# A change to a kernel

A Trainium2 kernel in Tile for eight cores. Each change is traced through the code before it is run; then its result is given, and at the end why.

## The inputs

From the reference program:

~~~python
kernel_name = 'mk_vit_tower_postln_d1_tok_img1024_r4_1adfb1'
~~~

The reference program's inputs, by name, type and shape, before any split over the cores:

~~~text
x: bfloat16 [64, 3, 96, 96]
L0_tok_ln1_g: bfloat16 [768]
L0_tok_ln1_b: bfloat16 [768]
L0_tok_W_proj: bfloat16 [768, 256]
L0_tok_b_proj: bfloat16 [256]
L0_tok_ln2_g: bfloat16 [256]
L0_tok_ln2_b: bfloat16 [256]
L0_tok_cls_token: bfloat16 [1, 1, 256]
L0_tok_pos_emb: bfloat16 [1, 37, 256]
L0_attn_Wq: bfloat16 [256, 256]
L0_attn_bq: bfloat16 [256]
L0_attn_Wk: bfloat16 [256, 256]
L0_attn_bk: bfloat16 [256]
L0_attn_Wv: bfloat16 [256, 256]
L0_attn_bv: bfloat16 [256]
L0_attn_Wo: bfloat16 [256, 256]
L0_attn_bo: bfloat16 [256]
L0_ffn_W_qkv: bfloat16 [256, 768]
L0_ffn_b_qkv: bfloat16 [768]
L0_ffn_W_gate: bfloat16 [256, 8]
L0_ffn_b_gate: bfloat16 [8]
L0_ffn_W_experts: bfloat16 [8, 256, 256]
L0_ffn_b_experts: bfloat16 [8, 256]
~~~

## The kernel

This version passes the check below.

~~~python
import numpy as np
import ml_dtypes
import concourse.bass as bass
import concourse.tile as tile
from concourse import mybir
BF = mybir.dt.bfloat16
F32 = mybir.dt.float32
ALU = mybir.AluOpType
ACT = mybir.ActivationFunctionType
AX = mybir.AxisListType
NWARM = 6
LAG = 5.0
def input_shard_spec():
    return {"x": (("core_a", "core_b", "hbm"), None, None, None)}
def _consts():
    c = np.zeros((128, 128 + 5 * 74 + 2), np.float32)
    for p in range(128):
        c[p, 498 + (p // 16) % 2] = 1.0
    c[:, :128] = np.eye(128)
    for u, base in enumerate((0, 64)):
        for j in range(37):
            c[base + j, 128 + (2 * u) * 74 + j] = 1.0
            c[base + j, 128 + (2 * u + 1) * 74 + 37 + j] = 1.0
    for j in range(74):
        c[j % 37, 128 + 4 * 74 + j] = 1.0
        c[37 + (j % 37 == 0), 128 + 4 * 74 + j] = 1.0
    return c.astype(ml_dtypes.bfloat16)
def kernel(tc, ins, outs):
    nc = tc.nc
    out = outs[0]
    V, S, P, T, Y = nc.vector, nc.scalar, nc.gpsimd, nc.tensor, nc.sync
    cst_d = nc.inline_tensor(_consts(), "cst_tab")
    from contextlib import ExitStack
    es = ExitStack()
    with es:
        W = es.enter_context(tc.sbuf_pool(name="wts", bufs=1))
        wk = es.enter_context(tc.sbuf_pool(name="work", bufs=2))
        ps = es.enter_context(tc.psum_pool(name="ps", bufs=4))
        def bank(q):
            return ps.tile([128, 512], F32, name=f"ps{q}", tag=f"ps{q}", bufs=(3, 3, 1)[q])
        X3 = W.tile([72, 2, 1536], BF, name="X3")
        Wr = W.tile([128, 2, 3, 256], BF, name="Wr")
        g1 = W.tile([128, 6], BF, name="g1")
        b1 = W.tile([128, 6], BF, name="b1")
        cst = W.tile([128, 128 + 372], BF, name="cst")
        x = ins["x"]
        ones = W.tile([128, 128], BF, name="ones")
        V.memset(ones[:], 1.0)
        warm = W.tile([128, 512], BF, name="warm")
        V.memset(warm[:], 0.0)
        wb = bank(1)
        for _ in range(NWARM):
            T.matmul(wb[:], ones[:], warm[:], start=True, stop=True)
        GB = W.tile([128, 6, 96], BF, name="GB")
        V.memset(GB[:], 0.0)
        xv = x[:, :, :, :].rearrange("(q b) c (h ph) w -> q (b c h) (ph w)", q=2, ph=16)
        Y.dma_start(out=X3[:, 0, :], in_=xv[0])
        S.dma_start(out=cst[:], in_=cst_d[:, :])
        S.dma_start(out=Wr[:].rearrange("p f c e -> p f (c e)"),
                    in_=ins["L0_tok_W_proj"][:, :].rearrange("(f p c) e -> p f (c e)", f=2, c=3))
        S.preload_act_table_set("natural_log_exp_and_others")
        Y.dma_start(out=g1[:].rearrange("p (f c) -> p f c", f=2),
                    in_=ins["L0_tok_ln1_g"][:].rearrange("(f p c) -> p f c", f=2, c=3), allow_slow_non_contiguous=True)
        Y.dma_start(out=X3[:, 1, :], in_=xv[1])
        Y.dma_start(out=b1[:].rearrange("p (f c) -> p f c", f=2),
                    in_=ins["L0_tok_ln1_b"][:].rearrange("(f p c) -> p f c", f=2, c=3), allow_slow_non_contiguous=True)
        ident = cst[:, 0:128]
        sel = [cst[:, 128 + 74 * i:128 + 74 * (i + 1)] for i in range(4)]
        araw = []
        for n in ("Wq", "Wk", "Wv", "Wo"):
            t = W.tile([128, 2, 256], BF, name="raw" + n)
            Y.dma_start(out=t[:], in_=ins["L0_attn_" + n][:, :].rearrange("(o p) i -> p o i", p=128))
            araw.append(t)
        ROWS = W.tile([128, 4, 256], BF, name="ROWS")
        V.memset(ROWS[:], 0.0)
        bprow, bqrow, bq2row, borow = [ROWS[:, i, :] for i in range(4)]
        bgrow = W.tile([128, 8], BF, name="bgrow")
        V.memset(bgrow[:], 0.0)
        BE = W.tile([128, 256], BF, name="BE")
        V.memset(BE[:], 0.0)
        GPr = W.tile([39, 512], BF, name="GPr")
        V.memset(GPr[:], 0.0)
        P.dma_start(out=bprow[0:1], in_=ins["L0_tok_b_proj"][:].unsqueeze(0))
        P.dma_start(out=GPr[37:38, 0:256], in_=ins["L0_tok_ln2_g"][:].unsqueeze(0))
        P.dma_start(out=GPr[0:37, 256:512], in_=ins["L0_tok_pos_emb"][0])
        P.dma_start(out=GPr[37:38, 256:512], in_=ins["L0_tok_ln2_b"][:].unsqueeze(0))
        P.dma_start(out=GPr[38:39, 256:512], in_=ins["L0_tok_cls_token"][0])
        Y.dma_start(out=bqrow[0:1], in_=ins["L0_attn_bq"][:].unsqueeze(0))
        Y.dma_start(out=borow[0:1], in_=ins["L0_attn_bo"][:].unsqueeze(0))
        bvc = W.tile([128, 2], BF, name="bvc")
        Y.dma_start(out=bvc[:], in_=ins["L0_attn_bv"][:].rearrange("(o p) -> p o", p=128), allow_slow_non_contiguous=True)
        Wf = W.tile([128, 2, 768], BF, name="Wf")
        Y.dma_start(out=Wf[:], in_=ins["L0_ffn_W_qkv"][:, :].rearrange("(o p) i -> p o i", p=128))
        Y.dma_start(out=bq2row[0:1], in_=ins["L0_ffn_b_qkv"][0:256].unsqueeze(0))
        Wg = W.tile([128, 2, 8], BF, name="Wg")
        Y.dma_start(out=Wg[:], in_=ins["L0_ffn_W_gate"][:, :].rearrange("(o p) i -> p o i", p=128), allow_slow_non_contiguous=True)
        Y.dma_start(out=bgrow[0:1], in_=ins["L0_ffn_b_gate"][:].unsqueeze(0))
        Y.dma_start(out=BE[0:8, :], in_=ins["L0_ffn_b_experts"][:, :])
        Y.dma_start(out=BE[8:9, :], in_=ins["L0_ffn_b_qkv"][512:768].unsqueeze(0))
        We = W.tile([128, 8, 2, 256], BF, name="We")
        for e in range(0, 8, 2):
            Y.dma_start(out=We[:, e:e + 2].rearrange("p e o f -> p (e o) f"),
                        in_=ins["L0_ffn_W_experts"][e:e + 2].rearrange("e (o p) f -> p (e o) f", p=128))
        XT = [W.tile([128, 6, 2, 74], BF, name=f"XT{q}") for q in range(2)]
        for q in range(2):
            V.memset(XT[q][:, :, :, 0:74:37], 0.0)
        eps5 = W.tile([128, 1], F32, name="eps5")
        V.memset(eps5[:], 1e-5)
        R = W.tile([96, 4, 74], BF, name="R")
        P.memset(R[64:96], 1.0)
        e32 = W.tile([96, 96], BF, name="e32")
        P.memset(e32[:], 0.0)
        P.memset(e32[0:1, 32:33], 1.0)
        e32c = W.tile([96, 1], BF, name="e32c")
        P.memset(e32c[:], 0.0)
        P.memset(e32c[32:33, :], 1.0)
        g1f = W.tile([128, 6], F32, name="g1f")
        mask = W.tile([128, 2], F32, name="mask")
        P.tensor_copy(mask[:], cst[:, 498:500])
        Wr6 = Wr[:].rearrange("p f c e -> p (f c) e")
        vps, epsvs = [None, None], [None, None]
        Wp = W.tile([128, 6, 256], BF, name="Wp")
        CB = W.tile([96, 256], BF, name="CB")
        Xw = [W.tile([72, 6, 256], BF, name=f"Xw{q}") for q in range(2)]
        SQ = [W.tile([128, 6, 148], BF, name=f"sq{q}") for q in range(2)]
        XF = [t[:].rearrange("p j u t -> p j (u t)") for t in XT]
        def x_windows(q):
            V.tensor_copy(Xw[q][:].rearrange("p w (a r) -> p w a r", a=16), X3[:, q, :].rearrange("p (a w r) -> p w a r", a=16, w=6))
        def x_transpose(q):
            tiles = []
            for f in range(2):
                t = bank(q)
                tb = t[:, 0:216].bitcast(BF)
                for w in range(6):
                    T.transpose(tb[:, w * 72:(w + 1) * 72], Xw[q][:, w, f * 128:(f + 1) * 128], ident[0:72, 0:72])
                tiles.append(tb)
            return tiles
        def x_evac(q, tiles):
            for f in range(2):
                src_ = tiles[f].rearrange("p (w b c h) -> p c b h w", w=6, b=4, c=3)
                dst_ = XT[q][:, 3 * f:3 * f + 3].rearrange("p c u (b t) -> p c (u b) t", b=2)[:, :, :, 1:37].rearrange("p c b (h w) -> p c b h w", w=6)
                (V.tensor_copy, S.copy)[f](dst_, src_)
            xa, sa = XF[q], SQ[q]
            V.tensor_tensor(sa[:, 0:3], xa[:, 0:3], xa[:, 0:3], op=ALU.mult)
            S.square(sa[:, 3:6], xa[:, 3:6])
        def x_sums(q):
            sp = bank(q)
            for k in range(2):
                for j in range(6):
                    T.matmul(sp[0:64, k * 148:(k + 1) * 148], ones[:, 0:64], (XF[q], SQ[q])[k][:, j, :],
                             start=(j == 0), stop=(j == 5))
            return sp
        def x_stats(q, sp):
            Rq = R[:, 2 * q:2 * q + 2, :].rearrange("p a b -> p (a b)")
            m2 = wk.tile([64, 148], F32, name="m2")
            S.activation(m2[:], sp[0:64, 0:148], ACT.Square, scale=1.0 / 768)
            V.tensor_scalar(Rq[0:32], sp[0:32, 0:148], 1.0 / 768, None, op0=ALU.mult)
            var = wk.tile([64, 148], F32, name="var")
            V.scalar_tensor_tensor(var[:], sp[0:64, 148:296], 1.0 / 768, m2[:], op0=ALU.mult, op1=ALU.subtract)
            lnv = wk.tile([64, 148], F32, name="lnv")
            S.activation(lnv[32:64], var[32:64], ACT.Ln, bias=eps5[32:64])
            S.activation(Rq[32:64], lnv[32:64], ACT.Exp, scale=0.5)
        def x_proj(q):
            vps[q] = [bank(q)[0:74, 0:256] for _ in range(2)]
            for pr in range(2):
                for j in range(6):
                    T.matmul(vps[q][pr], XT[q][:, j, pr, :], Wp[:, j, :], start=(j == 0), stop=False)
        def x_bias(q):
            for pr in range(2):
                T.matmul(vps[q][pr], R[:, 2 * q + pr, :], CB[:], start=False, stop=True)
            stp = bank(q)
            for u in range(2):
                T.matmul(stp[0:74, u:u + 1], R[:, 2 * q + u, :], e32c[:], start=True, stop=True)
            epsv = wk.tile([74, 2], F32, name="epsv")
            S.activation(epsv[:], stp[0:74, 0:2], ACT.Square, scale=float(np.sqrt(1e-5)))
            epsvs[q] = epsv
        WqT = W.tile([128, 2, 256], BF, name="WqT")
        WkT = W.tile([128, 2, 256], BF, name="WkT")
        WvT = W.tile([128, 2, 256], BF, name="WvT")
        WoT = W.tile([128, 2, 256], BF, name="WoT")
        GP = W.tile([74, 512], BF, name="GP")
        G2, PB = GP[:, 0:256], GP[:, 256:512]
        boB = W.tile([74, 256], BF, name="boB")
        bvb = W.tile([128, 2, 74], BF, name="bvb")
        P.tensor_copy(bvb[:], bvc[:].unsqueeze(2).broadcast_to([128, 2, 74]))
        ones2 = W.tile([128, 148], BF, name="ones2")
        P.memset(ones2[:], 1.0)
        def prep_w(wi, q):
            pt = bank(q)
            ptb = pt[:, 0:256].bitcast(BF).rearrange("p (i o) -> p i o", i=2)
            for it in range(2):
                for o in range(2):
                    T.transpose(ptb[:, it, o * 128:(o + 1) * 128], araw[wi][:, o, it * 128:(it + 1) * 128], ident)
            S.copy([WqT, WkT, WvT, WoT][wi][:], ptb)
        def prep_gp(q):
            gp = bank(q)
            T.matmul(gp[0:74, :], cst[0:39, 424:498], GPr[:], start=True, stop=True)
            S.copy(GP[:], gp[0:74, :])
        def prep_bo(q):
            pb = bank(q)
            for it in range(2):
                T.matmul(pb[0:74, 0:256], bvb[:, it, :], WoT[:, it, :], start=(it == 0), stop=False)
            T.matmul(pb[0:74, 0:256], ones[:, 0:74], borow[:], start=False, stop=True)
            S.copy(boB[:], pb[0:74, 0:256])
        ET = mybir.EngineType
        class LN:
            def __init__(self, dst, src, eps):
                self.dst, self.src, self.eps = dst, src, eps
            def stats(self):
                st = wk.tile([74, 2, 6], F32, name="st", bufs=4)
                self.mv = wk.tile([74, 2, 2], F32, name="mv", bufs=4)
                for u in range(2):
                    V.bn_stats(st[:, u], self.src[u])
                for u in range(2):
                    V.bn_aggr(self.mv[:, u], st[:, u])
            def rstd(self):
                mv = self.mv
                l = wk.tile([74, 2], F32, name="l", bufs=4)
                self.rs = rs = wk.tile([74, 2], F32, name="rs", bufs=4)
                if self.eps is None:
                    S.activation(l[:], mv[:, :, 1], ACT.Ln, bias=eps5[0:74])
                else:
                    V.tensor_tensor(l[:], mv[:, :, 1], self.eps, op=ALU.add)
                    S.activation(l[:], l[:], ACT.Ln)
                S.activation(rs[:], l[:], ACT.Exp, scale=-0.5)
            def apply(self):
                rs, mv = self.rs, self.mv
                nm = wk.tile([74, 1], F32, name="nmr", bufs=4)
                V.scalar_tensor_tensor(nm[:], mv[:, 1, 0:1], -1.0, rs[:, 1:2], op0=ALU.mult, op1=ALU.mult)
                V.tensor_scalar(self.dst[0], self.src[0], mv[:, 0, 0:1], rs[:, 0:1], op0=ALU.subtract, op1=ALU.mult)
                S.activation(self.dst[1], self.src[1], ACT.Identity, scale=rs[:, 1:2], bias=nm[:])
        def transpose_to(dst, src, q):
            t = bank(q)
            tb = t[:, 0:148].bitcast(BF).rearrange("p (u f q) -> p u f q", u=2, f=2)
            for u in range(2):
                for ft in range(2):
                    T.transpose(tb[:, u, ft, :], src[:, u, ft * 128:(ft + 1) * 128], ident[0:74, 0:74])
            S.copy(dst, tb)
        h_tm = W.tile([74, 4, 256], BF, name="h_tm")
        hres = W.tile([74, 4, 256], BF, name="hres")
        hT = W.tile([128, 4, 2, 74], BF, name="hT")
        h2 = W.tile([74, 4, 256], BF, name="h2")
        h2T = W.tile([128, 4, 2, 74], BF, name="h2T")
        fin = [W.tile([74, 256 + 8 * (i == 3)], BF, name=f"fin{i}") for i in range(4)]
        P.memset(fin[3][:, 256:264], 0.0)
        RZ = [W.tile([128, 2, 2, 16], F32, name=f"RZ{q}") for q in range(2)]
        PAD = 32
        half1 = W.tile([128, 101], BF, name="half1")
        P.memset(half1[:], 0.0)
        P.memset(half1[0:37, 0:64], 1.0)
        P.memset(half1[64:101, 64:101], 1.0)
        def order(later, earlier):
            tc.add_manual_dep(later.ins, earlier.ins.name, mybir.DependencyInfo(mybir.DependencyClass.NoSync, mybir.DependencyReason.DATA), reason="psum bank")
        class Attn:
            def __init__(self, li, xT, wq, wk_, wv, bq):
                self.li, self.xT, self.wq, self.wk, self.wv, self.bq = li, xT, wq, wk_, wv, bq
                self.V = W.tile([128, 4, 16, 17], BF, name=f"V{li}")
                P.memset(self.V[:, :, :, 16:17], 1.0)
                self.Pt = []
                for q in range(2):
                    t = W.tile([128, 1184 + PAD], BF, name=f"Pt{li}{q}")
                    P.memset(t[:, 1184:], 1.0)
                    self.Pt.append(t)
                self.QK = [W.tile([128, 6, 2, 74], BF, name=f"QK{li}{q}") for q in range(2)]
                self.A = [[W.tile([128, 256], BF, name=f"A{li}{q}{a}") for a in range(2)] for q in range(2)]
                self.sb, self.bk = [None, None], [None, None]
            def qk(self, q):
                xq, QK = self.xT[:, 2 * q:2 * q + 2], self.QK[q]
                t = bank(q)
                for ft in range(2):
                    for it in range(2):
                        T.matmul(t[:, ft * 148:(ft + 1) * 148].rearrange("p (u c) -> p u c", u=2), self.wk[:, it, ft * 128:(ft + 1) * 128],
                                 xq[:, :, it, :], start=(it == 0), stop=(it == 1))
                S.copy(QK[:, 2:6:3].rearrange("p s u c -> p s (u c)"), t[:, 0:296].rearrange("p (s c) -> p s c", s=2))
                tq = []
                for ft in range(2):
                    o_ = bank(q)[:, 0:148]
                    tq.append(o_)
                    T.matmul(o_, self.bq[:, ft * 128:(ft + 1) * 128], ones2[:], start=True, stop=False)
                    for it in range(2):
                        T.matmul(o_.rearrange("p (u c) -> p u c", u=2), self.wq[:, it, ft * 128:(ft + 1) * 128], xq[:, :, it, :], start=False, stop=(it == 1))
                for ft, par in ((0, 0), (1, 1), (1, 0), (0, 1)):
                    o_ = QK[:, 3 * ft + par].rearrange("p u c -> p (u c)")
                    if par == 0:
                        V.tensor_scalar(o_, tq[ft], mask[:, 0:1], None, op0=ALU.mult)
                    else:
                        S.mul(o_, tq[ft], mask[:, 1:2])
            def v(self, q):
                xq = self.xT[:, 2 * q:2 * q + 2]
                t = bank(2)
                for u in range(2):
                    for it in range(2):
                        T.matmul(t[0:64, u * 256:(u + 1) * 256], xq[:, u, it, 0:64], self.wv[:, it, :], start=(it == 0), stop=(it == 1))
                    for it in range(2):
                        T.matmul(t[64:101, u * 256:(u + 1) * 256], xq[:, u, it, 37:74], self.wv[:, it, :], start=(it == 0), stop=(it == 1))
                V.tensor_copy(self.V[0:101, 2 * q:2 * q + 2, :, 0:16], t[0:101].rearrange("p (u h d) -> p u h d", u=2, h=16))
            @staticmethod
            def place(i, u, ft):
                return (i, (u * 2 + ft) * 74) if i < 3 else (ft, 296 + u * 74)
            def score(self, q, i, u, ft, D):
                sb, QK, last = self.sb[q], self.QK[q], D is None
                r = slice(32 * i, 32 * i + 32)
                b_, o_ = self.place(i, u, ft)
                c = slice(o_, o_ + 74)
                d = slice((u * 2 + ft) * 74, (u * 2 + ft) * 74 + 74)
                mm = []
                mm.append(T.matmul(sb[b_][0:64, c], QK[r, 3 * ft + 2, u, 0:64],
                                   QK[r, 3 * ft:3 * ft + 2, u, 0:37], start=True, stop=last, tile_position=(32 * i, 0)))
                if not last:
                    mm.append(T.matmul(sb[b_][0:64, c], half1[:, 0:64], D[i][:, d], start=False, stop=True, tile_position=(0, 0)))
                mm.append(T.matmul(sb[b_][64:101, c], QK[r, 3 * ft + 2, u, 37:74],
                                   QK[r, 3 * ft:3 * ft + 2, u, 37:74], start=True, stop=last, tile_position=(32 * i, 64)))
                if not last:
                    mm.append(T.matmul(sb[b_][64:101, c], half1[:, 64:101], D[i][:, d], start=False, stop=True, tile_position=(0, 64)))
                return mm
            def scores(self, q, D=None):
                sb = self.sb[q] = [bank(q) for _ in range(3)]
                first = []
                for ft in range(2):
                    for u in range(2):
                        for i in range(3):
                            first += self.score(q, i, u, ft, D)
                for p_ in first[:-1]:
                    order(first[-1], p_)
                seen = wk.tile([128, 1], F32, name="seen")
                rd = V.tensor_copy(seen[64:65], sb[2][64:65, 295:296])
                for ft in range(2):
                    for u in range(2):
                        for s_ in self.score(q, 3, u, ft, D):
                            tc.add_manual_dep(s_.ins, rd.ins.name, mybir.DependencyInfo(mybir.DependencyClass.Sync, mybir.DependencyReason.DATA), reason="psum bank")
            def exps(self, q):
                for b_ in (2, 0, 1):
                    n = 444 if b_ < 2 else 296
                    S.activation(self.Pt[q][0:101, b_ * 444:b_ * 444 + n], self.sb[q][b_][0:101, 0:n], ACT.Exp, scale=0.25)
            def row_max(self, q):
                QK, D = self.QK[q], []
                idq = wk.tile([128, 37], BF, name="idq", bufs=1)
                V.tensor_tensor(idq[:], ident[:, 0:37], ident[:, 64:101], op=ALU.add)
                for i in range(4):
                    r = slice(32 * i, 32 * i + 32)
                    t = bank(q)
                    for g in range(8):
                        u, ft, par = g // 4, (g // 2) % 2, g % 2
                        T.matmul(t[0:64, g * 37:(g + 1) * 37], QK[r, 3 * ft + par, u, 0:64],
                                 QK[r, 3 * ft + 2, u, 0:37], start=True, stop=True, tile_position=(32 * i, 0))
                        T.matmul(t[64:101, g * 37:(g + 1) * 37], QK[r, 3 * ft + par, u, 37:74],
                                 QK[r, 3 * ft + 2, u, 37:74], start=True, stop=True, tile_position=(32 * i, 64))
                    mx = wk.tile([128, 8], F32, name="mx")
                    V.tensor_reduce(mx[0:101], t[0:101, 0:296].rearrange("p (g k) -> p g k", g=8), axis=AX.X, op=ALU.max)
                    V.tensor_scalar(mx[0:101], mx[0:101], -1.0, None, op0=ALU.mult)
                    d = wk.tile([128, 296], BF, name=f"D{i}", bufs=1)
                    P.memset(d[:], 0.0)
                    V.tensor_tensor(d[0:101].rearrange("p (g k) -> p g k", g=8), mx[0:101].unsqueeze(2).broadcast_to([101, 8, 37]),
                                    idq[0:101].unsqueeze(1).broadcast_to([101, 8, 37]), op=ALU.mult)
                    D.append(d)
                return D
            def pv(self, q):
                Pt = self.Pt[q]
                bk = self.bk[q] = [bank(q), bank(q)]
                for i in range(4):
                    for ft in range(2):
                        for par in range(2):
                            h = 8 * ft + 2 * i + par
                            for ab in range(2):
                                for u in range(2):
                                    kb, M = 64 * ab, (64, 37)[u]
                                    b_, o_ = self.place(i, u, ft)
                                    off = b_ * 444 + o_ + par * 37
                                    T.matmul(bk[ab][64 * u:64 * u + M, h * 17:h * 17 + 17], Pt[kb:kb + 37, off:off + M],
                                             self.V[kb:kb + 37, 2 * q + u, h, :], start=True, stop=True, tile_position=(kb, 64 * u))
            def norm(self, q):
                for ab in range(2):
                    ov = self.bk[q][ab][:, 0:272].rearrange("p (h d) -> p h d", h=16)
                    rz = RZ[q][0:101, self.li, ab]
                    V.reciprocal(rz, ov[0:101, :, 16])
                    V.tensor_tensor(self.A[q][ab][0:101, :].rearrange("p (h d) -> p h d", h=16), ov[0:101, :, 0:16],
                                    rz.unsqueeze(2).broadcast_to([101, 16, 16]), op=ALU.mult)
        at1 = Attn(0, hT, WqT, WkT, WvT, bqrow)
        at2 = Attn(1, h2T, Wf[:, :, 0:256], Wf[:, :, 256:512], Wf[:, :, 512:768], bq2row)
        Cs = [W.tile([74, 2, 128], BF, name=f"C{q}") for q in range(2)]
        for q in range(2):
            P.memset(Cs[q][:], 0.0)
            P.memset(Cs[q][:, :, 8:9], 1.0)
        class Stream:
            def __init__(self, q):
                self.q = q
                self.sl = slice(2 * q, 2 * q + 2)
                self.aT = W.tile([128, 2, 2, 74], BF, name=f"aT{q}")
                self.zn = W.tile([74, 2, 256], BF, name=f"zn{q}")
                self.xs = W.tile([128, 8, 2, 148], BF, name=f"xs{q}")
                self.Cb = W.tile([128, 9, 148], BF, name=f"Cb{q}")
            def e_stats(self):
                self.ln = LN([self.zn[:, 0], self.zn[:, 1]], vps[self.q], epsvs[self.q][:])
                self.ln.stats()
            def ln_rstd(self):
                self.ln.rstd()
            def ln_apply(self):
                self.ln.apply()
            def e_h(self):
                zn, hq = self.zn, h_tm[:, self.sl, :]
                V.tensor_tensor(zn[:], zn[:], G2.unsqueeze(1).broadcast_to([74, 2, 256]), op=ALU.mult)
                V.tensor_tensor(hq, zn[:], PB.unsqueeze(1).broadcast_to([74, 2, 256]), op=ALU.add)
            def e_res(self):
                hq = h_tm[:, self.sl, :]
                P.tensor_tensor(hres[:, self.sl, :], hq, boB[:].unsqueeze(1).broadcast_to([74, 2, 256]), op=ALU.add)
            def e_T(self):
                transpose_to(hT[:, self.sl], h_tm[:, self.sl, :], self.q)
            def sel_T(self):
                q, A = self.q, at1.A[self.q]
                t = bank(q)
                tv = t[:, 0:296].rearrange("p (u f q) -> p u f q", u=2, f=2)
                for u in range(2):
                    for ft in range(2):
                        for ab in range(2):
                            T.matmul(tv[:, u, ft, :], A[ab][0:101, ft * 128:(ft + 1) * 128], sel[2 * u + ab][0:101], start=(ab == 0), stop=(ab == 1))
                S.copy(self.aT[:], tv)
            def res(self):
                self.r_ = [bank(self.q)[0:74, 0:256] for _ in range(2)]
                for u in range(2):
                    T.matmul(self.r_[u], ident[0:74, 0:74], hres[:, 2 * self.q + u, :], start=True, stop=False)
            def wo(self):
                for u in range(2):
                    for it in range(2):
                        T.matmul(self.r_[u], self.aT[:, u, it, :], WoT[:, it, :], start=False, stop=(it == 1))
                self.ln = LN([h2[:, 2 * self.q + u, :] for u in range(2)], self.r_, None)
            def ln_stats(self):
                self.ln.stats()
            def h2_T(self):
                transpose_to(h2T[:, self.sl], h2[:, self.sl, :], self.q)
            def g_logits(self):
                q = self.q
                lg = bank(2)
                self.lv = lg[0:74, 0:16].rearrange("p (u e) -> p u e", u=2)
                for u in range(2):
                    for it in range(2):
                        T.matmul(self.lv[:, u], h2T[:, 2 * q + u, it, :], Wg[:, it, :], start=(it == 0), stop=False)
                    T.matmul(self.lv[:, u], ones[:, 0:74], bgrow[:], start=False, stop=True)
            def g_soft(self):
                lv = self.lv
                m8 = wk.tile([74, 2, 8], F32, name="m8")
                nm = wk.tile([74, 2], F32, name="nm")
                ex = wk.tile([74, 2, 8], F32, name="ex")
                sm = wk.tile([74, 2], F32, name="sm")
                em = wk.tile([74, 2, 8], F32, name="em")
                for u in range(2):
                    V.max(m8[:, u], lv[:, u])
                V.tensor_scalar(nm[:], m8[:, :, 0], -1.0, None, op0=ALU.mult)
                for u in range(2):
                    S.activation(ex[:, u], lv[:, u], ACT.Exp, bias=nm[:, u:u + 1], accum_out=sm[:, u:u + 1])
                self.m8, self.ex, self.sm, self.em = m8, ex, sm, em
            def g_comb(self):
                lv, m8, ex, sm, em = self.lv, self.m8, self.ex, self.sm, self.em
                V.reciprocal(sm[:], sm[:])
                for u in range(2):
                    V.scalar_tensor_tensor(em[:, u], lv[:, u], m8[:, u, 1:2], ex[:, u], op0=ALU.is_ge, op1=ALU.mult)
                for u in range(2):
                    V.tensor_scalar(Cs[self.q][:, u, 0:8], em[:, u], sm[:, u:u + 1], None, op0=ALU.mult)
            def g_bcast(self, half):
                C, e0, n = Cs[self.q], 4 * half, 4 + half
                cbp = bank(2)[:, 0:n * 74].bitcast(BF)
                for k in range(n):
                    for u in range(2):
                        e = e0 + k
                        w_ = C[:, u, e:e + 1].broadcast_to([74, 128]) if e < 8 else C[:, u]
                        T.transpose(cbp[:, (2 * k + u) * 74:(2 * k + u + 1) * 74], w_, ident[0:74, 0:74])
                S.copy(self.Cb[:, e0:e0 + n], cbp.rearrange("p (e c) -> p e c", c=148))
            def g_xs(self, half):
                es = slice(4 * half, 4 * half + 4)
                for ft in range(2):
                    V.tensor_tensor(self.xs[:, es, ft].rearrange("p e (u t) -> p e u t", u=2), self.Cb[:, es].rearrange("p e (u t) -> p e u t", u=2),
                                    h2T[:, self.sl, ft].unsqueeze(1).broadcast_to([128, 4, 2, 74]), op=ALU.mult)
            def check(self):
                q = self.q
                rz = RZ[q][0:101].rearrange("p l a h -> p (l a h)")
                big = wk.tile([128, 64], F32, name="big")
                bad = wk.tile([128, 64], BF, name="bad")
                P.tensor_scalar(big[0:101], rz, 1e-30, 1e30, op0=ALU.is_lt, op1=ALU.mult)
                P.tensor_tensor(bad[0:101], big[0:101], rz, op=ALU.add)
                t = bank(q)
                T.matmul(t[0:74, 0:64], ones[0:101, 0:74], bad[0:101], start=True, stop=True)
                m = wk.tile([74, 8], F32, name="m")
                V.max(m[:], t[0:74, 0:64])
                V.tensor_scalar(fin[3][:, 256 + q:257 + q], m[:, 0:1], 1e20, None, op0=ALU.is_ge)
            def again(self):
                self.safe(at1)
                self.res()
                self.sel_T()
                self.wo()
                self.ln_stats()
                self.ln_rstd()
                self.ln_apply()
                self.h2_T()
                self.safe(at2)
                self.g_logits()
                self.g_soft()
                self.g_comb()
                for u in range(2):
                    self.g_bcast(u)
                    self.g_xs(u)
                self.moe(0)
                self.moe(1)
                self.moe_sum()
                self.o_T()
                self.ln_stats()
                self.ln_rstd()
                self.ln_apply()
            def safe(self, a):
                q = self.q
                a.qk(q)
                a.v(q)
                D = a.row_max(q)
                a.scores(q, D)
                a.exps(q)
                a.pv(q)
                a.norm(q)
            def moe(self, half):
                q = self.q
                if half == 0:
                    self.fm = bank(q)
                fm = self.fm
                if half == 1:
                    for ft in range(2):
                        fs = slice(ft * 128, (ft + 1) * 128)
                        T.matmul(fm[:, ft * 148:(ft + 1) * 148], BE[:, fs], self.Cb[:, 8, :], start=False, stop=False)
                for e in range(4 * half, 4 * half + 4):
                    for it in range(2):
                        for ft in range(2):
                            fs = slice(ft * 128, (ft + 1) * 128)
                            T.matmul(fm[:, ft * 148:(ft + 1) * 148], We[:, e, it, fs], self.xs[:, e, it, :], start=(e + it + ft == 0), stop=False)
            def moe_sum(self):
                q, fm = self.q, self.fm
                self.xo = wk.tile([128, 2, 2, 74], BF, name="xo")
                for u in range(2):
                    for ft in range(2):
                        fs = slice(ft * 128, (ft + 1) * 128)
                        for ab in range(2):
                            T.matmul(fm[:, (ft * 2 + u) * 74:(ft * 2 + u + 1) * 74], at2.A[q][ab][0:101, fs], sel[2 * u + ab][0:101],
                                     start=False, stop=(u + ft + ab == 3))
                V.tensor_tensor(self.xo[:], fm[:, 0:296].rearrange("p (f u t) -> p f u t", f=2, u=2), h2T[:, self.sl].rearrange("p u f t -> p f u t"), op=ALU.add)
            def o_T(self):
                rb = [bank(self.q)[0:74, 0:128].bitcast(BF) for _ in range(2)]
                for u in range(2):
                    for ft in range(2):
                        T.transpose(rb[u][:, ft * 128:(ft + 1) * 128], self.xo[:, ft, u, :], ident)
                self.ln = LN([fin[2 * self.q + u][:, 0:256] for u in range(2)], rb, None)
        every = [W.tile([74, 8, 256 + 8 * (i == 3)], BF, name=f"every{i}") for i in range(4)]
        ov = out[:, :, :].rearrange("(r a two) t e -> a (two t) r e", r=8, two=2)
        def gather(q):
            mine = range(2 * q, 2 * q + 2)
            with tc.collective(replica_groups=[list(range(8))], shared_outs=[every[i][:] for i in mine], sems=2) as cc:
                inc = [cc.remote_dma_broadcast_einops(every[i][:], fin[i][:], remote_sem=cc.sems[i % 2], repeat="R p f -> S p R f") for i in mine]
                for i in mine:
                    cc.wait_inc(cc.sems[i % 2], inc[i % 2], acquire=[every[i][:]])
            for i in mine:
                (Y, (Y, S)[q])[i % 2].dma_start(out=ov[i], in_=every[i][:, :, 0:256])
        st = [Stream(q) for q in range(2)]
        def steps(q, t):
            s = st[q]
            L = []
            def add(dt, fn, *a):
                L.append((t + dt, q, fn, a))
            add(0.0, s.e_stats)
            add(1.0, s.ln_rstd)
            add(1.7, s.ln_apply)
            add(2.4, s.e_h)
            add(3.2, s.e_T)
            for a, b in ((at1, 4.1), (at2, 14.4)):
                add(b, a.qk, q)
                add(b + 0.7, a.v, q)
                add(b + 1.5, a.scores, q)
                add(b + 2.4, a.exps, q)
                add(b + 3.0, a.pv, q)
                add(b + 4.4, a.norm, q)
            add(5.5, s.e_res)
            add(8.4, s.res)
            add(9.5, s.sel_T)
            add(10.4, s.wo)
            add(11.2, s.ln_stats)
            add(12.2, s.ln_rstd)
            add(12.9, s.ln_apply)
            add(13.5, s.h2_T)
            add(14.5, s.g_logits)
            add(15.1, s.g_soft)
            add(15.9, s.g_comb)
            add(16.2, s.g_bcast, 0)
            add(16.3, s.g_xs, 0)
            add(16.4, s.g_bcast, 1)
            add(16.5, s.g_xs, 1)
            add(19.0, s.check)
            add(17.5, later, s.moe, 0)
            add(17.5, later, s.moe, 1)
            add(20.6, s.moe_sum)
            add(22.9, s.o_T)
            add(23.5, s.ln_stats)
            add(24.5, s.ln_rstd)
            add(25.2, s.ln_apply)
            add(25.8, gather, q)
            sl = slice(2 * q, 2 * q + 2)
            add(0.1, fill, XF[q][:, 0:3, :], 2)
            add(0.1, fill, SQ[q][:, 3:6, :], 2)
            add(0.1, fill, Wp[:, 0:2, :], 2)
            add(4.0, fill, hT[:, sl], 2)
            add(5.8, fill, at1.QK[q][:, 3:6], 2)
            add(7.0, fill, at1.Pt[q][0:101, 0:512], 2)
            add(7.0, fill, at1.Pt[q][0:101, 672:1184], 2)
            add(9.0, fill, at1.A[q][1][0:101, :], 3)
            add(10.0, fill, s.aT[:], 8)
            add(14.2, fill, h2T[:, sl], 2)
            add(16.0, fill, at2.QK[q][:, 3:6], 2)
            add(17.2, fill, at2.Pt[q][0:101, 0:512], 2)
            add(17.2, fill, at2.Pt[q][0:101, 672:1184], 2)
            if q == 0:
                add(18.9, fill, at2.A[q][1][0:101, :], 4)
            return L
        def now(fn, *a):
            fn(*a)
        def later(fn, *a):
            with tc.high_priority(-50000):
                fn(*a)
        fl = ps.tile([128, 512], F32, name="fill", tag="fill", bufs=1)
        def fill(dep, n):
            k, m = dep.shape[0], dep.shape[1]
            parts = [dep[:, j] for j in range(m)] if len(dep.shape) > 2 else [dep[:, 0:m // 2], dep[:, m // 2:m]]
            with tc.high_priority(-100000):
                for _ in range(n):
                    for p_ in parts:
                        T.matmul(fl[:, 0:p_.free_size()], ones[0:k, :], p_, start=True, stop=True)
        with tc.manual_schedule(engines={ET.PE, ET.DVE, ET.Activation}):
            x_windows(0)
            t0 = x_transpose(0)
            S.copy(g1f[:], g1[:])
            x_evac(0, t0)
            x_windows(1)
            sp0 = x_sums(0)
            t1 = x_transpose(1)
            S.mul(GB[:, :, 0:1], g1[:].unsqueeze(2), -1.0)
            S.copy(GB[:, :, 32:33], b1[:].unsqueeze(2))
            x_stats(0, sp0)
            cb = bank(1)
            T.matmul(cb[0:96, 0:256], e32[:], bprow[0:96], start=True, stop=False)
            for j in range(6):
                V.tensor_scalar(Wp[:, j, :], Wr6[:, j, :], g1f[:, j:j + 1], None, op0=ALU.mult)
                T.matmul(cb[0:96, 0:256], GB[:, j, :], Wr6[:, j, :], start=False, stop=(j == 5))
            S.copy(CB[:], cb[0:96, 0:256])
            x_proj(0)
            x_evac(1, t1)
            x_bias(0)
            prep_gp(2)
            sp1 = x_sums(1)
            x_stats(1, sp1)
            x_proj(1)
            x_bias(1)
        L = steps(0, 0.0) + steps(1, LAG)
        L += [(1.2, 0, prep_w, (0, 0)), (1.8, 0, prep_w, (1, 0)), (3.3, 0, prep_w, (2, 0)), (5.0, 0, prep_w, (3, 1)), (5.2, 0, prep_bo, (1,))]
        for _, _, fn, a in sorted(L, key=lambda x: x[0]):
            fn(*a)
        flag = W.tile([1, 1], mybir.dt.int32, name="flag")
        V.tensor_reduce(flag[:], every[3][0:1, :, 256:258], axis=AX.XY, op=ALU.max)
        fl = nc.values_load(flag[:], min_val=0, max_val=1)
        with tc.If(fl == 1, preferred_fallthrough_block=False):
            for q in range(2):
                st[q].again()
            for q in range(2):
                gather(q)
~~~

## The check

Each version is built for the chip and then run in the instruction-level simulator with its race detector on. The run must end, and the outputs must be finite and agree with the reference within bounds. A version can fail by a data race, a semaphore race, a deadlock, NaN or inf, wrong values, a read of memory that it has not written, or a refusal by the build. The simulator fills memory that was never written with NaN and refuses most reads of bytes that still belong to an earlier tile. Tile gives a tile its slot at its first write; tiles of one tag take their slots in the order in which the code first writes them, while other ready work may be reordered; a deadlock over slots is found when the kernel is built.

## Change 1, to the kernel above

~~~diff
--- before.py
+++ after.py
@@ -222,7 +222,7 @@
                 else:
                     V.tensor_tensor(l[:], mv[:, :, 1], self.eps, op=ALU.add)
                     S.activation(l[:], l[:], ACT.Ln)
-                S.activation(rs[:], l[:], ACT.Exp, scale=-0.5)
+                self.rs_op = S.activation(rs[:], l[:], ACT.Exp, scale=-0.5)
             def apply(self):
                 rs, mv = self.rs, self.mv
                 nm = wk.tile([74, 1], F32, name="nmr", bufs=4)
@@ -328,10 +328,12 @@
                     for u in range(2):
                         for s_ in self.score(q, 3, u, ft, D):
                             tc.add_manual_dep(s_.ins, rd.ins.name, mybir.DependencyInfo(mybir.DependencyClass.Sync, mybir.DependencyReason.DATA), reason="psum bank")
-            def exps(self, q):
+            def exps(self, q, after=None):
                 for b_ in (2, 0, 1):
                     n = 444 if b_ < 2 else 296
-                    S.activation(self.Pt[q][0:101, b_ * 444:b_ * 444 + n], self.sb[q][b_][0:101, 0:n], ACT.Exp, scale=0.25)
+                    ex = S.activation(self.Pt[q][0:101, b_ * 444:b_ * 444 + n], self.sb[q][b_][0:101, 0:n], ACT.Exp, scale=0.25)
+                    if after is not None and b_ != 2:
+                        order(ex, after.ln.rs_op)
             def row_max(self, q):
                 QK, D = self.QK[q], []
                 idq = wk.tile([128, 37], BF, name="idq", bufs=1)
@@ -568,8 +570,9 @@
                 add(b, a.qk, q)
                 add(b + 0.7, a.v, q)
                 add(b + 1.5, a.scores, q)
-                add(b + 2.4, a.exps, q)
-                add(b + 3.0, a.pv, q)
+                after = st[1 - q] if (a is at1) == (q == 1) else None
+                add(b + 2.4 if after is None else (12.25 + LAG, 12.25 - LAG)[q], a.exps, q, after)
+                add(b + 3.2, a.pv, q)
                 add(b + 4.4, a.norm, q)
             add(5.5, s.e_res)
             add(8.4, s.res)
@@ -601,14 +604,14 @@
             add(0.1, fill, Wp[:, 0:2, :], 2)
             add(4.0, fill, hT[:, sl], 2)
             add(5.8, fill, at1.QK[q][:, 3:6], 2)
-            add(7.0, fill, at1.Pt[q][0:101, 0:512], 2)
-            add(7.0, fill, at1.Pt[q][0:101, 672:1184], 2)
+            add(7.31, fill, at1.Pt[q][0:101, 0:512], 2)
+            add(7.31, fill, at1.Pt[q][0:101, 672:1184], 2)
             add(9.0, fill, at1.A[q][1][0:101, :], 3)
             add(10.0, fill, s.aT[:], 8)
             add(14.2, fill, h2T[:, sl], 2)
             add(16.0, fill, at2.QK[q][:, 3:6], 2)
-            add(17.2, fill, at2.Pt[q][0:101, 0:512], 2)
-            add(17.2, fill, at2.Pt[q][0:101, 672:1184], 2)
+            add(17.45, fill, at2.Pt[q][0:101, 0:512], 2)
+            add(17.45, fill, at2.Pt[q][0:101, 672:1184], 2)
             if q == 0:
                 add(18.9, fill, at2.A[q][1][0:101, :], 4)
             return L
~~~

### Trace

1. The hunks in order.
 - `rstd` keeps its last ACT instruction as `self.rs_op`; no buffer changes.
 - `exps` gains `after=None`. It names each Exp `ex` and, for `b_` 0 and 1, calls `order(ex, after.ln.rs_op)`. It touches `Pt[q]` and the three `sb[q]` banks of tag `ps{q}`.
 - `steps` picks `after`, moves some `exps` to new times, and moves all `pv` from b+3.0 to b+3.2.
 - The four fills on `at1.Pt` and `at2.Pt` move from 7.0 to 7.31 and from 17.2 to 17.45. They write the `fl` bank.

2. Which `exps` carry `after`? The test is `(a is at1) == (q == 1)`.
 - q=0, at1: True == False, None, time 4.1+2.4 = 6.5.
 - q=0, at2: False == False, so `st[1]`. The offset is (17.25, 7.25)[0] = 17.25, plus t=0, giving 17.25.
 - q=1, at1: True == True, so `st[0]`. The offset is 7.25, plus t=5, giving 12.25.
 - q=1, at2: False == True, None, time 5+16.8 = 21.8.
 `st = [Stream(q) for q in range(2)]` stands before `steps` is called, so `st[1 - q]` exists.

3. Does `after.ln.rs_op` exist, and is it the intended one, when `exps` runs? `after.ln` is evaluated at the call.
 - At 12.25, `st[0].ln` was replaced by `wo` at 10.4, and `rstd` of that LN ran at 12.2, setting `rs_op`.
 - At 17.25, `st[1].ln` came from its `wo` at 15.4, and `rstd` ran at 17.2.
 The gap of 0.05 is far above float rounding, so there is no AttributeError and the earlier instruction is already traced. In `again`, `safe` calls `a.exps(q)` with the default None, so no edge is drawn there.

4. Is the edge legal? `order` takes `later.ins` and `earlier.ins.name`. `rd = V.tensor_copy(...)` is already used with `rd.ins.name`, so an engine call returns such an object. Both ends are ScalarE activations, and the edge is NoSync. No data passes over the edge: `rs` is not read by `exps`. The Trainium skill's page on PSUM states that the ScalarE queue is strict FIFO, which is all that an issue-order edge needs. Nothing here stands in for a data wait.

5. Can the new edges close a cycle? First edge: Exp of at1, q=1 after rstd of stream 0.
 - Stream 0's rstd at 12.2 needs ln_stats, wo, sel_T, res, and at1 norm/pv of q=0, plus `WoT` and `boB`. Those use tag `ps0`, with `prep_w(3,1)` and `prep_bo(1)` at 5.0 and 5.2 on `ps1`.
 - Scores of q=1 take all three `ps1` slots at 5+5.6 = 10.6, after the prep tiles. Nothing that stream 0 needs is first written in `ps1` after 10.6.
 - Tag `ps2`: q=1 `v` is at 9.8; the next use is g_logits of q=0 at 14.5, past the rstd.
 No cycle through this edge.

6. Second edge: Exp of at2, q=0 after rstd of stream 1 at 17.2. That rstd needs exps(1) at 12.25, pv 12.3, norm 13.5, res 13.4, sel_T 14.5, wo 15.4 and ln_stats 16.2, all on `ps1`. Exps(1) in turn needs stream 0's rstd of 12.2, long before stream 0's at2. The chain runs forward only. `boB`, `hres` and `aT{q}` are not held by at2 of q=0. No cycle.

7. Do the longer-held score banks block someone?
 - q=1: banks held from 10.6 to 12.25. The next `bank(1)` calls are pv at 12.3 and res at 13.4.
 - q=0: held from 15.9 to 17.25. In that window stream 0 calls only `g_bcast`, which uses `bank(2)`; the next `bank(0)` call is at 17.5.
 So no tile of the same tag is requested inside either window. Nothing between the old and new times reads `Pt` either, since the fills and `pv` come after the Exp.

8. Order of exps, pv, fills, norm.
 - q=0, at1: 6.5, 7.3, 7.31, 8.5.
 - q=1, at1: 12.25, 12.3, 12.31, 13.5.
 - q=0, at2: 17.25, fill 17.45, pv 17.6, norm 18.8.
 - q=1, at2: 21.8, fill 22.45, pv 22.6, norm 23.8.
 Had the fills stayed at 12.0 and 17.2, they would have been traced ahead of the Exps and read unwritten `Pt`. Columns 0:512 and 672:1184 on partitions 0:101 are covered by the Exps (0:444, 444:888, 888:1184). The scores write rows 0:64 and 64:101, so those rows are real data.

9. A changed crossing: pv of at2 was at 17.4, before `moe(0)` at 17.5; it is now at 17.6, after it (22.6 against 22.5 for q=1). Tag `ps0` is therefore first written in the order sb×3, `fm`, bk×2, the check tile, rb×2. Can this lock?
 - When the Exps finish, all three sb slots are free; `fm` takes one and bk takes two, three of three.
 - `fm` is held until `moe_sum` at 20.6. The check tile at 19.0 takes a bk slot freed by `norm` at 18.8.
 - Stream 0's rb tiles at 22.9 find at least two slots free.
 The count is the same as before, where bk took two and `fm` the third.

10. `moe` runs under `tc.high_priority(-50000)` while pv has normal priority. Could pv starve on `fm`? pv cannot write its tiles until `fm` is first written, so the first moe matmul must be issuable by itself. It reads `We` and `xs[:, 0, 0]`, and xs comes from `g_xs(0)` at 16.3 through `g_bcast` on `ps2`. `moe(1)` reads `Cb[:, 8]` from 16.4. None needs at2's pv; only `moe_sum` reads `at2.A`. When pv is blocked, moe is ready and outranks the fills at -100000. This costs at most time. For q=1, g_xs is at 21.3 and 21.5, also before 22.5.

11. Accumulation in `fm`: `start=(e + it + ft == 0)` is true only for the first matmul in its own bank. The Trainium skill's PSUM page says such a matmul clears the whole bank's bits in its quadrants. pv's starts go to other banks, so no bits of `fm` are cleared by the swap.

12. Do Exps of bank 2 now meet a writer? Only `b_ != 2` carries the edge. Head group i=3 is placed in banks `ft` = 0 and 1, and bank 2 is complete by then. Reads of banks 0 and 1 still follow their matmuls as tracked accesses. No collision arises.

13. Work tiles: `l`, `rs`, `mv` and `st` have bufs=4 and no lifetime is changed by keeping an instruction handle. No operand or arithmetic changes, so values are the same.

14. Forecast: the riskiest new access is the bank-0 order of `fm` ahead of bk. It closes because three slots serve `fm` plus two bk, and `moe` reads nothing that pv produces. The `rs_op` lookup closes on 12.2 < 12.25 and 17.2 < 17.25. What stays open is only how the scheduler ranks the low-priority first write against pv, and the lines give it no cycle. The version should pass.

Verdict before the run: it passes the check (chance of passing: 88 in 100).

### Result

The version passed the check.

## Why change 1 passed

A near version read memory that it had not written, or went out of bounds:

~~~text
concourse.bass_interp.WorkerFailure: Worker process crashed during simulation: 1 (exit code 1), 2 (exit code 1), 3 (exit code 1), 4 (exit code 1), 5 (exit code 1), 6 (exit code 1), 7 (exit code 1), 8 (exit code 1)
Worker 1 raised RuntimeError: Attempt to read data for sbuf tensor Pt01_219 (id: 62) accessed memory that's uninitialized
(The other workers' errors are in this exception's `raised`, and on stderr.)
~~~

From that version to this one:

~~~diff
--- before.py
+++ after.py
@@ -605,12 +605,12 @@
             add(4.0, fill, hT[:, sl], 2)
             add(5.8, fill, at1.QK[q][:, 3:6], 2)
-            add(7.0, fill, at1.Pt[q][0:101, 0:512], 2)
-            add(7.0, fill, at1.Pt[q][0:101, 672:1184], 2)
+            add(7.31, fill, at1.Pt[q][0:101, 0:512], 2)
+            add(7.31, fill, at1.Pt[q][0:101, 672:1184], 2)
             add(9.0, fill, at1.A[q][1][0:101, :], 3)
             add(10.0, fill, s.aT[:], 8)
             add(14.2, fill, h2T[:, sl], 2)
             add(16.0, fill, at2.QK[q][:, 3:6], 2)
-            add(17.2, fill, at2.Pt[q][0:101, 0:512], 2)
-            add(17.2, fill, at2.Pt[q][0:101, 672:1184], 2)
+            add(17.45, fill, at2.Pt[q][0:101, 0:512], 2)
+            add(17.45, fill, at2.Pt[q][0:101, 672:1184], 2)
             if q == 0:
                 add(18.9, fill, at2.A[q][1][0:101, :], 4)
~~~

The change delays two `exps` calls: `at1` for q=1 to 7.25 + 5 = 12.25, and `at2` for q=0 to 17.25. The low-priority fills that multiply `Pt` are traced in order of time. A read traced ahead of its writer has nothing to wait for, so the place most easily broken is the fill's position.

The near version kept the fills at 7.0 and 17.2. For q=1 the `at1` fill stood at 12.0, ahead of the Exps at 12.25. Columns 0:1184 of that tile are first written by those Exps; the earlier `P.memset(t[:, 1184:], 1.0)` covers the pad alone. The message names `Pt01_219`, which `name=f"Pt{li}{q}"` makes li=0, q=1: this tile. The `at2` fill for q=0 at 17.2 against 17.25 had the same fault, though no run shows it.

The lines `add(7.31, fill, ...)` and `add(17.45, fill, ...)` put the fills at 12.31 and 17.45. Before the change, `exps` at b + 2.4 gave 6.5 and 16.8 plus t, ahead of 7.0 and 17.2 plus t.

The rule, a read traced after its writer, follows from the code; the message confirms the unwritten read. The ACT edges point to `rs_op` instructions already traced (12.2 and 17.2) and close no cycle.

On a chip. No chip run of this version is shown, and a pass in the simulator leaves that open.

The trace in hindsight. Step 8 decided it: it named the near version's fault, fills at "12.0 and 17.2" ahead of the Exps, and its times 12.31 and 17.45 recount correctly. Two statements are false as written. The first is step 7, "stream 0 calls only `g_bcast`". Between 15.9 and 17.25 stream 0 also runs `g_comb`, `g_xs` and fills; none of them calls `bank(0)`, so its conclusion stands. The second is step 10, "only `moe_sum` reads `at2.A`": for q=0 the line `add(18.9, fill, at2.A[q][1][0:101, :], 4)` reads it too, after `norm` at 18.8, and `moe` does not, so that conclusion stands as well. Step 14's open doubt, how the scheduler ranks `fm`'s low-priority first write against pv, rested on unprinted scheduler behaviour; the pass shows no slot deadlock there.

To carry over. When a writer is moved later in a time-sorted list of Tile steps, recompute the time of every reader of its tile for each stream, low-priority filler matmuls included, and check that each still sorts after the writer.
